# A change to a kernel

A Trainium2 kernel in raw Bass. Each change is traced through the code before it is run; then its result is given, and at the end why.

## The inputs

The reference program's inputs, by name, type and shape:

~~~text
x: float32 [8, 512, 2048]
ctx_4096: float32 [8, 512, 2048]
g_xattn: float32 [1]
g_ffn: float32 [1]
L0_ffn_W_base: float32 [2048, 2048]
L0_ffn_b_base: float32 [2048]
L0_ffn_W_gate: float32 [8, 2048]
L0_ffn_W_thr: float32 [2048]
L0_ffn_b_thr: float32 [1]
L0_ffn_A_w: float32 [8, 16, 2048]
L0_ffn_B_w: float32 [8, 2048, 16]
~~~

## The kernel

This version passes the check below. Parts that the changes do not touch are left out, as marked.

~~~python
import concourse.bass as bass
from concourse import mybir
from contextlib import ExitStack
import numpy as np
B, L, D = 8, 512, 2048
C = 512
HALF = L // 2
NCH = D // C
STEPS = B * NCH
CT = C // 128
TT = L // 128
TOPK = int(2 * np.log(L))
EPS = 1e-5
ROWS = B * L // 128
E, R = 8, 16
KD = D // 128
NG = E * R + E + 1
SCALING = 2.0
MAX_THRESHOLD = 0.125
N_SCALE, W_SCALE = 16.0, 64.0
UP = 256.0
ER, OR, EI, OI = range(4)
W_COLS, V_COLS, P_COLS, O_COLS = 4 * 2 * 128, 4 * 128, 4 * HALF, 4 * 128
# ... lines 24 to 31 left out
        part = (a.astype(np.float32).view(np.uint32) & np.uint32(0xFFFF0000)).view(np.float32)
# ... lines 33 to 35 left out
def dft_tables():
    g = np.arange(128)[None, :].astype(np.float64)
    even, odd, half = 2 * np.pi * 2 * g / L, 2 * np.pi * (2 * g + 1) / L, np.pi
    def forward(at):
        at = at[:, None]
        ei = -np.sin(even * at)
        return np.cos(even * at), np.cos(odd * at), ei, -np.sin(odd * at)
    t = np.arange(HALF).astype(np.float64)
    w = np.stack(forward(t))
    w[EI, :, 0] = np.cos(half * t)
    m = 112 - 16 * (np.arange(128) // 16) + np.arange(128) % 16 + 0.5
    v = np.stack(forward(m))
    v[EI, :, 0] = -np.sin(half * m)
    def by_block(a, rows):
        return a.reshape(a.shape[0], rows, 128, 128).transpose(2, 0, 1, 3).reshape(128, -1)
    p = np.stack([np.cos(even.T * t), np.cos(odd.T * t), -np.sin(even.T * t), -np.sin(odd.T * t)], axis=1) * 2 / L
    p[0, ER] /= 2
    p[0, EI] = np.cos(half * t) / L
    o = np.stack([np.cos(even.T * m), np.cos(odd.T * m), np.sin(even.T * m), np.sin(odd.T * m)], axis=1) * 2 / L
    o[0, ER] /= 2
    o[0, EI] = -np.sin(half * m) / L
    o /= UP
    last = np.zeros((128, 4, 128), np.float32)
    for n, a in enumerate((-2 * v[ER].sum(0), -2 * v[OR].sum(0), -4 * v[ER].sum(0), np.ones(128))):
        a = np.round(a) if n != 1 else a
        high, mid, low = bf16_parts(a)
        for r, part in enumerate((high, high, high, mid, mid, low)):
            last[r, n] = part
    parts = [by_block(v, 1), p.reshape(128, -1), o.reshape(128, -1), np.eye(128),
             last.reshape(128, -1)]
    return np.concatenate(parts, axis=1).astype(np.float32), split16(by_block(w, 2))
# ... lines 67 to 69 left out
def newton(dve, step, done, sqrt_done, sqrt_n, var, std, tmp, mean, scale, bias, factor):
# ... lines 71 to 76 left out
    dve.tensor_tensor(tmp[:, :], tmp[:, :], var[:, :], ALU.mult).then_inc(step, 1)
    dve.wait_ge(step, done + 3)
    dve.tensor_scalar(tmp[:, :], tmp[:, :], -0.5 * factor, 1.5 * factor, ALU.mult, ALU.add).then_inc(step, 1)
    dve.wait_ge(step, done + 4)
    dve.tensor_tensor(scale[:, :], scale[:, :], tmp[:, :], ALU.mult).then_inc(step, 1)
    dve.wait_ge(step, done + 5)
    dve.scalar_tensor_tensor(out=bias[:, :], in0=mean, scalar=-1.0, in1=scale[:, :],
                             op0=ALU.mult, op1=ALU.mult).then_inc(step, 1)
def mirrored_rows(a):
# ... lines 86 to 93 stand in the diff
    x2_rows = nc.dram_tensor("x2_scratch", (ROWS, 128, D), f32, kind="Internal").ap()
    parts = [nc.dram_tensor(n, (2 * B, 2, 128, D), f32, kind="Internal").ap() for n in ("parts_ahead", "parts_behind")]
# ... lines 96 to 100 left out
    with whole:
        def sem(name):
            return whole.enter_context(nc.semaphore(name))
        def keep(name, shape, dt=f32):
            return whole.enter_context(nc.sbuf_tensor(name, shape, dt))
        ident = keep("ident", [128, 128])
        gates_raw = keep("gates_raw", [128, 2])
        gates = keep("gates", [128, 2])
        rows_mem = keep("rows_mem", [128, 4, D])
        b_rows = keep("b_rows", [128, D])
        parts_mem = keep("parts_mem", [128, D * 2 + 148])
        corr_mem = keep("corr_mem", [128, D])
        norm = keep("norm", [128, D])
        ln2_scale, ln2_bias = keep("ln2_scale", [128, 1]), keep("ln2_bias", [128, 1])
        stats, mv_ln2 = keep("stats2", [128, NCH, 6]), keep("mv2", [128, 2])
        var_ln2, std_ln2, tmp_ln2 = keep("var2", [128, 1]), keep("std2", [128, 1]), keep("tmp2", [128, 1])
# ... lines 117 to 129 stand in the diff
            o_tab = table[:, O_AT:I_AT].rearrange("p (a q) -> p a q", a=4)
            xt = rows_mem[:, 0, :].rearrange("p (a c) -> p a c", a=TT)
            qf = rows_mem[:, 1, :].rearrange("p (a c) -> p a c", a=TT)
# ... lines 133 to 156 stand in the diff
            x_stats = sb("x_stats", [128, TT, NCH, 6])
            x_shift = sb("x_shift", [128, TT])
            x_sum, x_sq = sb("x_sum", [128, TT, NCH]), sb("x_sq", [128, TT, NCH])
# ... lines 160 to 174 left out
            out_kept, parts_stored = sem("out_kept"), sem("parts_stored")
# ... lines 176 to 181 left out
            x_normed, q_folded, v_symmed = sem("x_normed"), sem("q_folded"), sem("v_symmed")
            neg_made = sem("neg_made")
            v_joined = sem("v_joined")
            q_made, q_used, v_made, v_copied = sem("q_made"), sem("q_used"), sem("v_made"), sem("v_copied")
# ... lines 186 to 192 left out
            term_made, term_added, out_made = sem("term_made"), sem("term_added"), sem("out_made")
            late_added = sem("late_added")
# ... lines 195 to 202 left out
            def sync_attention(sp):
# ... lines 204 to 242 left out
                sp.dma_start(table[:, P_AT:I_AT], tables[:, P_AT:I_AT]).then_inc(table_loaded, 16)
                sp.dma_start(gates_raw[:, 0:1], g_xattn.to_broadcast([128, 1])).then_inc(gates_loaded, 16)
                sp.dma_start(gates_raw[:, 1:2], g_ffn.to_broadcast([128, 1])).then_inc(gates_loaded, 16)
                load_v(1)
                load_v_last(1)
# ... lines 248 to 254 stand in the diff
                        load_v_last(i + 2)
# ... lines 256 to 258 left out
                    if i + NCH + 2 < STEPS:
# ... lines 260 to 275 stand in the diff
                    sp.wait_ge(xstat_used, STEPS - NCH)
                    sp.wait_ge(parts_stored, 192 * NCH)
                    sp.dma_start(norm[:, :], x_rows[0]).then_inc(first_loaded, 16)
# ... lines 279 to 293 stand in the diff
                def turn_scales():
# ... lines 295 to 297 left out
                    for n in range(2):
                        mm = pe.matmul(bank[7][:, 4 * n:4 * n + 4], order[:, n, :], ln1_rows[:, :, 1 - n::2],
                                       start=True, stop=True)
                    mm.then_inc(ln1_turned, 1)
# ... lines 302 to 326 left out
                def q_spectra(i, four):
                    pe.wait_ge(q_folded, 4 * (i + 1))
                    for half in range(2):
                        pe.wait_ge(v_copied, 4 * i + 3 + half)
                        for row in range(2):
                            mm = pe.matmul(pair(four, half)[:, row, :], v_tab[:, 2 * half + row, :],
# ... lines 333 to 391 left out
                def out_tiles(c, at, four, h):
# ... lines 393 to 399 left out
                    to = pair(four, 1 - h)
                    for part in range(2):
                        for row in range(2):
                            slot = 2 * part + row
                            mm = pe.matmul(to[:, part, :], o_tab[:, slot, :], spec_o[:, h, slot, :],
                                           start=(row == 0), stop=(part == 1 and row == 1))
                        if part == 0:
                            mm = pe.matmul(to[:, 0, :], last_tab[:, 3, :], v_last[:, at, :], start=False, stop=True)
# ... lines 408 to 415 left out
                def step(i, par, phase):
# ... lines 417 to 426 left out
                    if i >= 1:
# ... lines 428 to 434 stand in the diff
                        out_tiles(i - 1, (phase - 1) % NCH, mine, 0)
                steps(pe, step)
            def scalar_attention(act):
                def normalise(i):
                    act.wait_ge(x_loaded, 16 * (i + 1))
                    act.wait_ge(ln1_ready, i // NCH + 1)
                    for t in range(TT):
                        act.activation(xt[:, t, :], xt[:, t, :], ACT.Identity, bias=ln1_bias[:, t:t + 1],
# ... lines 443 to 449 stand in the diff
                    act.wait_ge(v_made, first + 1)
                    act.activation(spec[:, 0:2, :], real[:, 0:1, :].to_broadcast([128, 2, C]), ACT.Copy)
                    act.activation(spec[:, 2, :], real[:, 1, :], ACT.Copy).then_inc(v_copied, 1)
                    act.wait_ge(v_made, first + 2)
                    act.activation(spec[:, 3, :], imag[:, 0, :], ACT.Copy, scale=ei_scale[:, :])
                    act.activation(spec[:, 4, :], imag[:, 1, :], ACT.Copy)
                    act.wait_ge(v_copied, first + 1)
                    act.activation(spec[0:1, 0, :], imag[0:1, 0, :], ACT.Copy).then_inc(v_copied, 1)
# ... lines 458 to 535 left out
                act.wait_ge(gates_loaded, 32)
# ... lines 537 to 549 stand in the diff
                        take_stats(i + NCH + 1, (phase + 1) % NCH)
# ... lines 551 to 558 left out
                    if phase == NCH - 2 and i + NCH + 1 < STEPS:
# ... lines 560 to 565 stand in the diff
                        keep_out(i - 1, mine, 0)
# ... lines 567 to 569 left out
            def vector_attention(dve):
                def split_last():
# ... lines 572 to 574 left out
                    dve.tensor_tensor(last_rest, last_raw, last_split[:, 0, :], ALU.subtract).then_inc(last_step, 1)
# ... lines 576 to 578 left out
                    dve.tensor_tensor(last_rest, last_rest, last_split[:, 1, :], ALU.subtract).then_inc(last_step, 1)
# ... lines 580 to 586 stand in the diff
                        dve.wait_ge(corr_made, i)
                    if i >= 2:
                        dve.wait_ge(term_added, 6 * (i - 1))
                    dve.wait_ge(q_made, 2 * i + 1)
                    dve.tensor_tensor(prod_a[:, 0:2, :], real, k[:, 1:3, :], ALU.mult)
                    dve.tensor_tensor(prod_b[:, 2:4, :], real, k[:, 3:5, :], ALU.mult).then_inc(q_used, 1)
                    dve.wait_ge(q_made, 2 * i + 2)
                    dve.tensor_tensor(prod_b[:, 0:2, :], imag, k[:, 3:5, :], ALU.mult).then_inc(qk_made, 1)
# ... lines 595 to 597 left out
                    dve.tensor_tensor(prod_a[:, 2:4, :], imag, prod_b[:, 2:4, :], ALU.subtract).then_inc(q_used, 1)
                def w_low(c, four):
                    if c >= 1:
                        dve.wait_ge(wspec_made, 4 * c)
                    for y in range(2):
                        dve.wait_ge(w_hi_made, 3 * c + 2 + y)
                        dve.scalar_tensor_tensor(out=wt16[:, 1, 2 * y:2 * y + 2, :], in0=pair(four, y), scalar=UP,
# ... lines 605 to 611 stand in the diff
                            dve.wait_ge(out_made, 2 * c)
# ... lines 613 to 615 left out
                        dve.tensor_tensor(o0r, real, v[:, 1:3, :], ALU.mult).then_inc(term_made, 1)
                        dve.tensor_tensor(term[:, 0], real, v[:, 3:5, :], ALU.mult).then_inc(term_made, 1)
                        dve.tensor_tensor(o1r, real, v1[:, 1:3, :], ALU.mult).then_inc(term_made, 1)
                        dve.tensor_tensor(term[:, 1], real, v1[:, 3:5, :], ALU.mult).then_inc(term_made, 1)
# ... lines 620 to 717 left out
                def step(i, par, phase):
# ... lines 719 to 730 left out
                    if i >= 1:
# ... lines 732 to 738 stand in the diff
                split_last()
                for t in range(TT):
# ... lines 741 to 763 left out
            def gpsimd_attention(pool):
# ... lines 765 to 802 left out
                def step(i, par, phase):
# ... lines 804 to 815 left out
                    if i == 0:
# ... lines 817 to 838 stand in the diff
            def nt(par, part):
                return spare[:, 2 + part] if par else nt_mem[:, part]
            bias = b_rows
            thr_b, out_gate = sb("thr_b", [128, 1]), sb("out_gate", [128, 1])
            logit = sb("logit", [128, NG])
            lmax, esum, erec, wsum, wzero = (sb(n, [128, 1]) for n in ("lmax", "esum", "erec", "wsum", "wzero"))
            thr = sb("thr", [128, 1])
            gate = sb("gate", [128, E])
# ... lines 847 to 876 stand in the diff
            x2_loaded = sem("x2_loaded")
            out_stored = sem("out_stored")
            normed = sem("normed")
# ... lines 880 to 887 left out
            def fleast(i):
                return i if isinstance(i, int) else FLOOP[0]
            def fmost(i):
                return i if isinstance(i, int) else FLOOP[1] - 1
            def tiles(eng, step):
# ... lines 893 to 896 left out
                        step(2 * m + (FLOOP[0] + u), u)
# ... lines 898 to 914 stand in the diff
                    if fleast(i) >= 2:
                        sp.wait_ge(base_made, i - 1)
                    for part, (source, made) in enumerate(((norm_hi, norm_hi_made), (norm_lo, norm_lo_made))):
                        sp.wait_ge(made, i)
                        sp.nop(nofuse=True)
                        sp.dma_start(nt(par, part), source, transpose=True).then_inc(nt_loaded[par], 16)
# ... lines 921 to 926 left out
                def step(i, par):
# ... lines 928 to 930 left out
                    sp.nop(nofuse=True)
# ... lines 932 to 965 stand in the diff
                    if par == 1:
                        pe.wait_ge(nt_loaded[1], 32 * (i // 2 + 1))
                    elif fleast(i) >= 1:
                        pe.wait_ge(nt_loaded[0], 32 * (i // 2))
                    acc = logit_bank[:, 0:NG]
                    for k in range(KD):
                        pe.matmul(acc, nt(par, 0)[:, k, :], ag_hi[:, k, :], start=(k == 0), stop=False)
                        pe.matmul(acc, nt(par, 0)[:, k, :], ag_lo[:, k, :], start=False, stop=False)
                        mm = pe.matmul(acc, nt(par, 1)[:, k, :], ag_hi[:, k, :], start=False, stop=(k == KD - 1))
# ... lines 975 to 980 stand in the diff
                                    pe.wait_ge(out_ready, 4 * (i - 1) + o + 1)
                                mm = pe.matmul(dense[o][:, :], nt(par, part)[:, k, :], w[:, k, o * 512:(o + 1) * 512],
                                               start=(k == 0 and n == 0), stop=False)
                    mm.then_inc(base_made, 1)
                def turn_hw(i):
                    pe.wait_ge(gate_step, GATE_OPS * (i + 1))
                    if fleast(i) >= 1:
# ... lines 988 to 993 stand in the diff
                        cols = slice(o * 512, (o + 1) * 512)
                        pe.matmul(dense[o][:, :], hwt_hi[:, :], b_hi[:, cols], start=False, stop=False)
                        pe.matmul(dense[o][:, :], hwt_hi[:, :], b_lo[:, cols], start=False, stop=False)
                        pe.matmul(dense[o][:, :], hwt_lo[:, :], b_hi[:, cols], start=False, stop=True)\
                          .then_inc(dense_made, 1)
                def step(i, par):
                    base(i, par)
                    turn_hw(i)
# ... lines 1002 to 1010 stand in the diff
                act.activation(std_ln2[:, :], var_ln2[:, :], ACT.Sqrt).then_inc(ln2_sqrt, 1)
            def normalise_rows(act, i):
                act.wait_ge(ln2_step, LN2_OPS * (i + 1))
                act.wait_ge(x2_kept, 16 * (i + 1))
# ... lines 1015 to 1030 stand in the diff
                        act.wait_ge(nt_loaded[1], 32 * ((i - 1) // 2 + 1))
# ... lines 1032 to 1038 stand in the diff
                    if fleast(i) >= 1:
                        act.wait_ge(gate_step, GATE_OPS * i)
                    act.activation(logit[:, :], logit_bank[:, 0:NG], ACT.Copy, scale=DESCALE)\
# ... lines 1042 to 1048 left out
                def hw_hi(i):
                    if fleast(i) >= 1:
                        act.wait_ge(dense_made, 4 * i)
                    act.wait_ge(hw_turned, i + 1)
# ... lines 1053 to 1059 stand in the diff
                        act.wait_ge(norm_lo_made, i - 1)
                    act.nop(nofuse=True)
                    act.dma_start(norm[:, :], x_rows[i]).then_inc(norm_loaded, 16)
# ... lines 1063 to 1065 left out
                def load_sine(i, par):
                    act.wait_ge(formed, 2 * i + 1)
                    act.nop(nofuse=True)
                    act.dma_start(addend, parts[par][i // 2, 1]).then_inc(sine_loaded, 16)
                def keep_x2(i, par):
                    act.wait_ge(formed, 2 * (i + 1))
                    act.nop(nofuse=True)
                    act.dma_start(x2_rows[i], norm[:, :]).then_inc(x2_kept, 16)
                    if fmost(i) + 1 < ROWS:
# ... lines 1075 to 1081 stand in the diff
                    if fmost(i) + 2 < ROWS:
                        load_norm(i + 2)
                        if fleast(i) == 0:
                            hw_hi(i)
                        load_sine(i + 2, par)
# ... lines 1087 to 1103 stand in the diff
                for q in range(NCH):
                    op = dve.bn_stats(stats[:, q, :], norm[:, q * C:(q + 1) * C])
                op.then_inc(ln2_step, 1)
                dve.wait_ge(ln2_step, LN2_OPS * i + 1)
                dve.nop(nofuse=True)
                dve.bn_aggr(mv_ln2[:, :], stats[:, :, :].rearrange("p a b -> p (a b)")).then_inc(ln2_step, 1)
                dve.wait_ge(ln2_step, LN2_OPS * i + 2)
                dve.tensor_scalar(var_ln2[:, :], mv_ln2[:, 1:2], EPS, None, ALU.add).then_inc(ln2_step, 1)
            def scale_rows(dve, i):
                if fleast(i) >= 1:
                    dve.wait_ge(normed, i)
                newton(dve, ln2_step, LN2_OPS * i + 3, ln2_sqrt, i + 1, var_ln2, std_ln2, tmp_ln2, mv_ln2[:, 0:1],
                       ln2_scale, ln2_bias, N_SCALE)
            def vector_dense(dve):
# ... lines 1118 to 1142 left out
                def hw_lo(i):
# ... lines 1144 to 1146 left out
                    dve.tensor_tensor(hwt_lo[:, :], hw_bank[:, 0:128], hwt_hi[:, :], ALU.subtract).then_inc(hwt_lo_made, 1)
                def finish(i, par):
                    dve.wait_ge(bias_added, i + 1)
                    for o in range(4):
                        cols = slice(o * 512, (o + 1) * 512)
                        dve.wait_ge(dense_made, 4 * i + o + 1)
                        dve.scalar_tensor_tensor(out=row[:, cols], in0=dense[o][:, :], scalar=out_gate[:, :],
# ... lines 1154 to 1165 stand in the diff
                dve.tensor_scalar(thr_b[:, :], thr_b[:, :], -1.0, None, ALU.mult).then_inc(bias_ready, 1)
                tiles(dve, step)
            def gpsimd_dense(pool):
                def remainder(i, par):
                    pool.wait_ge(norm_hi_made, i)
                    if par == 0:
                        pool.wait_ge(nt_loaded[1], 32 * ((i - 1) // 2 + 1))
                    elif fleast(i) >= 2:
                        pool.wait_ge(nt_loaded[0], 32 * ((i - 1) // 2))
                    pool.tensor_tensor(norm_lo, norm[:, :], norm_hi, ALU.subtract).then_inc(norm_lo_made, 1)
                def form(i, par):
                    pool.wait_ge(norm_loaded, 32 * i)
                    pool.tensor_tensor(norm[:, :], norm[:, :], addend, ALU.add).then_inc(formed, 1)
# ... lines 1179 to 1191 stand in the diff
                @block.sync
# ... lines 1193 to 1207 left out
                @block.gpsimd
# ... lines 1209 to 1223 stand in the diff
    out = nc.dram_tensor("out_0_dram", (B, L, D), mybir.dt.float32, kind="ExternalOutput").ap()
    flamingo_kernel(nc, *args, out)
    r = _run(nc, [arrays], core_ids=[0])
    return r.results[0]["out_0_dram"]
~~~

## The check

Each version is built for the chip and then run in the instruction-level simulator with its race detector on. The run must end, and the outputs must be finite and agree with the reference within bounds. A version can fail by a data race, a semaphore race, a deadlock, NaN or inf, wrong values, a read of memory that it has not written, or a refusal by the build. The simulator fills memory that was never written with NaN and refuses most reads of bytes that still belong to an earlier tile.

## Change 1, to the kernel above

~~~diff
--- before.py
+++ after.py
@@ -86,8 +86,8 @@
     n, p = np.arange(128) // 16, np.arange(128) % 16
     after, before = 128 + (7 - n) * 16 + p, n * 16 + 15 - p
     return a[:, np.stack([after, 256 + after, before, 256 + before], axis=1), :]
-def flamingo_kernel(nc, x, ctx_v, g_xattn, g_ffn, w_base, b_base, w_gate, w_thr, b_thr, a_w, b_w,
-                    tables, tables16, x_rows_mirrored, v_rows_mirrored, out):
+def flamingo_kernel(nc, x, ctx_v, g_xattn, g_ffn, w_t, b_base, ag_t, b_thr, b_t, x_rows_mirrored, v_rows_mirrored,
+                    tables, tables16, out):
     f32, f16, bf16 = mybir.dt.float32, mybir.dt.float16, mybir.dt.bfloat16
     ALU, ACT, AX = mybir.AluOpType, mybir.ActivationFunctionType, mybir.AxisListType
     ds = bass.ds
@@ -117,13 +117,27 @@
         banks = whole.enter_context(nc.psum_tensor("bank", [128, 8, 512], f32))
         bank = [banks[:, n, :] for n in range(8)]
         b_loaded, first_loaded, formed, x2_kept = sem("b_loaded"), sem("first_loaded"), sem("formed"), sem("x2_kept")
-        row_loaded = [sem(f"row_loaded{n}") for n in range(4)]
+        chunk_loaded = [sem(f"chunk_loaded{n}") for n in range(KD)]
+        ag_loaded, ag_scaled, ag_hi_made, ag_lo_made = sem("ag_loaded"), sem("ag_scaled"), sem("ag_hi_made"), sem("ag_lo_made")
+        b_scaled, b_hi_made, b_lo_made = sem("b_scaled"), sem("b_hi_made"), sem("b_lo_made")
+        chunk_scaled, early_hi, early_lo = sem("chunk_scaled"), sem("early_hi"), sem("early_lo")
+        first_turned, first_hi, first_lo = sem("first_turned"), sem("first_hi"), sem("first_lo")
+        gated = rows_mem[:, 2:4, :].rearrange("p a c -> p (a c)")[:, 0:KD * NG]
         ident_loaded, gates_loaded, gates_ready = sem("ident_loaded"), sem("gates_loaded"), sem("gates_ready")
+        w_rows = w_t.rearrange("(k p) o -> k p o", p=128)
         with ExitStack() as s:
             def sb(name, shape, dt=f32):
                 return s.enter_context(nc.sbuf_tensor(name, shape, dt))
+            spectra = [sb("spectra0", [128, 2, 5, C])]
+            v_odd = sb("v_odd", [128, 2, C])
+            halves = sb("halves", [128, CT, C])
+            prods = sb("prods", [128, 2, 4, C])
+            wt_mem = sb("wt", [128, TT * C])
+            table16 = sb("table16", [128, 2 * W_COLS], f16)
+            spectra.append(sb("spectra1", [128, 2, 5, C]))
+            term = sb("term", [128, 4, 2, C])
+            spec_o = sb("spec_o", [128, 2, 4, C])
             table = sb("table", [128, I_AT])
-            table16 = sb("table16", [128, 2 * W_COLS], f16)
             w_tab = table16[:, :].rearrange("p (h a j g) -> p h a j g", h=2, a=4, j=2)
             v_tab = table[:, 0:P_AT].rearrange("p (a g) -> p a g", a=4)
             p_tab = table[:, P_AT:O_AT].rearrange("p (a q) -> p a q", a=4)
@@ -133,24 +147,17 @@
             q_sym = parts_mem[:, D:2 * D].rearrange("p (a c) -> p a c", a=TT)
             vt = rows_mem[:, 2, :].rearrange("p (a c) -> p a c", a=TT)
             v_sym = rows_mem[:, 3, :].rearrange("p (a c) -> p a c", a=TT)
-            v_odd = sb("v_odd", [128, 2, C])
             v_last = sb("v_last", [LAST_ROWS, 4, C], bf16)
             last_tab = sb("last_tab", [LAST_ROWS, 4, 128], bf16)
             last_split = sb("last_split", [B * D // 256, 3, 256], bf16)
-            spec_v1 = sb("spec_v1", [128, 2, 5, C])
-            spec_v = sb("spec_v", [128, 2, 5, C])
-            prods = sb("prods", [128, 2, 4, C])
+            spec_v1, spec_v = ([spectra[n][:, which] for n in range(2)] for which in range(2))
             prod_a = prods[:, 0]
             prod_b = prods[:, 1]
-            halves = sb("halves", [128, CT, C])
             odd_part = halves[:, :, 0:HALF]
             corr = corr_mem[:, :].rearrange("p (a c) -> p a c", a=CT)
             top = sb("top", [128, CT, 16])
             neg_max, w_sum, w_inv = sb("neg_max", [128, CT]), sb("w_sum", [128, CT]), sb("w_inv", [128, CT])
-            wt_mem = sb("wt", [128, TT * C])
             wt16 = wt_mem[:, :].bitcast(f16).rearrange("p (h a c) -> p h a c", h=2, a=TT)
-            spec_o = sb("spec_o", [128, 2, 4, C])
-            term = sb("term", [128, 4, 2, C])
             ei_scale = sb("ei_scale", [128, 1])
             kept = parts_mem[:, 0:D].rearrange("p (h a c) -> p h a c", h=2, a=2)
             xstat = norm[:, :].rearrange("p (a c) -> p a c", a=TT)
@@ -248,7 +255,6 @@
                 load_stats(NCH)
                 load_x(1)
                 sp.dma_start(table16[:, :], tables16).then_inc(table16_loaded, 16)
-                b_view = b_rows[:, :].rearrange("p (n e r) -> p n e r", e=E, r=R)
                 def step(i, par, phase):
                     if i + 2 < STEPS:
                         load_v(i + 2)
@@ -260,16 +266,25 @@
                         load_stats(i + NCH + 2)
                     if 1 <= i and i + 2 < STEPS:
                         load_x(i + 2)
-                    if NCH <= i < NCH + E:
-                        e = i - NCH
-                        sp.dma_start(b_view[:, :, e, :], b_w[e].rearrange("(n p) r -> p n r", p=128)).then_inc(b_loaded, 16)
+                    if i == NCH:
+                        sp.dma_start(b_rows[:, :], b_t).then_inc(b_loaded, 16)
                     if i == STEPS - 2:
                         first_tile()
+                        sp.wait_ge(v_symmed, 2 * STEPS)
+                        sp.wait_ge(v_joined, 2 * STEPS)
+                        sp.wait_ge(v_made, 4 * STEPS)
+                        sp.dma_start(gated, ag_t.rearrange("p k c -> p (k c)")).then_inc(ag_loaded, 16)
                     if i == STEPS - 1:
                         sp.wait_ge(formed, 2)
                         sp.dma_start(x2_rows[0], norm[:, :]).then_inc(x2_kept, 16)
-                        for m in range(4):
-                            early_weights(m)
+                        for n in range(4):
+                            if n == 2:
+                                sp.wait_ge(ag_lo_made, 1)
+                            sp.dma_start(rows_mem[:, n, :], w_rows[n]).then_inc(chunk_loaded[n], 16)
+                    if i == STEPS:
+                        sp.wait_ge(late_added, 3)
+                        for n in range(4, 8):
+                            sp.dma_start(chunk_place(n), w_rows[n]).then_inc(chunk_loaded[n], 16)
                     if i >= 1:
                         store(i - 1)
                 def first_tile():
@@ -279,15 +294,6 @@
                     sp.wait_ge(q_folded, 4 * STEPS)
                     for n in range(2):
                         sp.dma_start(rows_mem[:, n, :], parts[0][0, n]).then_inc(first_loaded, 16)
-                def early_weights(m):
-                    if m <= 1:
-                        sp.wait_ge(formed, 2)
-                    elif m == 2:
-                        sp.wait_ge(v_symmed, 2 * STEPS)
-                        sp.wait_ge(v_joined, 2 * STEPS)
-                    else:
-                        sp.wait_ge(v_made, 4 * STEPS)
-                    sp.dma_start(rows_mem[:, m, :], w_base[m * 128:(m + 1) * 128, :]).then_inc(row_loaded[m], 16)
                 for i in range(STEPS + 1):
                     step(i, i % 2, i % NCH)
             def tensor_attention(pe):
@@ -428,7 +434,7 @@
                         out_tiles(i - 1, (phase - 1) % NCH, mine, 1)
                         if i == STEPS:
                             pe.wait_ge(term_made, 12 * STEPS)
-                            turn_weights(pe, 0)
+                            turn_first(pe)
                     if i + 1 < STEPS:
                         q_spectra(i + 1, other)
                     if i >= 1:
@@ -443,7 +449,7 @@
                                        scale=ln1_scale[:, t:t + 1]).then_inc(x_normed, 1)
                 def copy_v(n, par, four, whole_v):
                     real, imag = pair(four, 0), pair(four, 1)
-                    spec = (spec_v if whole_v else spec_v1)[:, par]
+                    spec = (spec_v if whole_v else spec_v1)[par]
                     first = 4 * n + 2 * whole_v
                     if not whole_v and n >= 2:
                         act.wait_ge(term_made, 12 * (n - 1))
@@ -537,13 +543,28 @@
                 act.activation(gates[:, :], gates_raw[:, :], ACT.Tanh).then_inc(gates_ready, 1)
                 act.wait_ge(gates_ready, 1)
                 take_stats(NCH, 0)
+                def scale(place, loaded, count, scaled, n):
+                    act.wait_ge(loaded, count)
+                    act.activation(place, place, ACT.Copy, scale=W_SCALE).then_inc(scaled, 1)
+                    act.wait_ge(scaled, n)
+                def early_chunk(n):
+                    act.activation(w_hi[:, n, :], chunk_place(n), ACT.Copy).then_inc(early_hi, 1)
                 def step(i, par, phase):
                     mine, other = X(par), X(1 - par)
                     if i >= 1:
                         copy_w(i - 1, other)
+                    if i == STEPS - 1:
+                        scale(gated, ag_loaded, 16, ag_scaled, 1)
+                        act.wait_ge(q_made, 2 * STEPS)
+                        act.activation(ag_hi.rearrange("p k c -> p (k c)"), gated, ACT.Copy).then_inc(ag_hi_made, 1)
+                        scale(b_rows[:, :], b_loaded, 16, b_scaled, 1)
                     if i == STEPS:
                         deviation_rows(act, 0)
+                        early_chunk(0)
                         normalise_rows(act, 0)
+                        for n in range(1, 4):
+                            scale(chunk_place(n), chunk_loaded[n], 16, chunk_scaled, n + 1)
+                            early_chunk(n)
                     if i + 1 < STEPS:
                         normalise(i + 1)
                     if 1 <= i and i + NCH + 1 < STEPS:
@@ -560,6 +581,10 @@
                         deviation(i // NCH + 1)
                     if i >= 1:
                         keep_out(i - 1, mine, 1)
+                    if i == STEPS - 1:
+                        scale(chunk_place(0), chunk_loaded[0], 16, chunk_scaled, 1)
+                    if i == STEPS:
+                        first_high(act)
                     if i < STEPS:
                         scale_w(i)
                     if i >= 1:
@@ -580,7 +605,7 @@
                     dve.wait_ge(last_step, 4)
                     dve.tensor_copy(last_split[:, 2, :], last_rest).then_inc(last_step, 1)
                 def q_times_k(i, par, four):
-                    k = spec_v[:, par]
+                    k = spec_v[par]
                     real, imag = pair(four, 0), pair(four, 1)
                     dve.wait_ge(v_copied, 4 * (i + 1))
                     if i >= 1:
@@ -605,7 +630,7 @@
                                                  in1=wt16[:, 0, 2 * y:2 * y + 2, :], op0=ALU.mult, op1=ALU.subtract)\
                             .then_inc(w_lo_made, 1)
                 def w_times_v(c, par, mine, other, y):
-                    v, v1 = spec_v[:, par], spec_v1[:, par]
+                    v, v1 = spec_v[par], spec_v1[par]
                     o0r, o0i, o1r, o1i = spec_o[:, 0, 0:2, :], spec_o[:, 0, 2:4, :], spec_o[:, 1, 0:2, :], spec_o[:, 1, 2:4, :]
                     if y == 0:
                         if c >= 1:
@@ -732,7 +757,7 @@
                         w_times_v(i - 1, 1 - par, mine, other, 1)
                     if i == STEPS:
                         late_sums(i - 1)
-                        weights_lo(dve, 0, 2)
+                        first_low(dve)
                     if i < STEPS:
                         largest(i, mine)
                         select(i, i // NCH + 1 if more else None)
@@ -817,22 +842,37 @@
                         join_v(1)
                     if i + 1 < STEPS:
                         halve_q(pool, i + 1)
+                    if i == STEPS:
+                        early_low(pool, 0)
                     if i >= 1:
                         sum_wv(i - 1, 0, 3)
                     if i + 1 < STEPS:
                         fold_q(pool, i + 1)
                     if 1 <= i < STEPS:
                         sum_wv(i - 1, 3, 6)
+                    if i == STEPS - 1:
+                        pool.wait_ge(ag_hi_made, 1)
+                        pool.tensor_tensor(ag_lo.rearrange("p k c -> p (k c)"), gated, ag_hi.rearrange("p k c -> p (k c)"),
+                                           ALU.subtract).then_inc(ag_lo_made, 1)
+                    if i == STEPS:
+                        pool.wait_ge(late_added, 3)
+                        for n in range(1, 4):
+                            early_low(pool, n)
                 steps(pool, step)
         with ExitStack() as s:
             def sb(name, shape, dt=f32):
                 return s.enter_context(nc.sbuf_tensor(name, shape, dt))
-            w_hi, w_lo = sb("w_hi", [128, KD, D], f16), sb("w_lo", [128, KD, D], f16)
+            w_parts = sb("w_parts", [128, KD, 2, D], f16)
+            w_hi, w_lo = w_parts[:, :, 0, :], w_parts[:, :, 1, :]
+            def chunk_place(n):
+                if n < 4 or n in (13, 15):
+                    return rows_mem[:, n if n < 4 else 0, :]
+                return w_parts[:, 15 if n == 14 else n + 3].rearrange("p a c -> p (a c)").bitcast(f32)
             parts16, corr16 = parts_mem[:, :].bitcast(f16), corr_mem[:, :].bitcast(f16)
-            nt_mem = parts16[:, 0:2 * D].rearrange("p (a k t) -> p a k t", a=2, k=KD)
+            nt_mem = corr16.rearrange("p (a k t) -> p a k t", a=2, k=KD)
             ag_hi, ag_lo = (parts16[:, 2 * D + n * KD * NG:2 * D + (n + 1) * KD * NG].rearrange("p (k c) -> p k c", k=KD)
                             for n in range(2))
-            b_hi, b_lo = corr16[:, 0:D], corr16[:, D:2 * D]
+            b_hi, b_lo = parts16[:, 0:D], parts16[:, D:2 * D]
             row, addend = rows_mem[:, 0, :], rows_mem[:, 1, :]
             spare = rows_mem[:, 2:4, :].rearrange("p a c -> p (a c)").bitcast(f16).rearrange("p (a k t) -> p a k t", a=4, k=KD)
             norm_hi, norm_lo = (spare[:, a].rearrange("p k t -> p (k t)") for a in range(2))
@@ -847,30 +887,11 @@
             hw = sb("hw", [128, E * R])
             hwt_hi, hwt_lo = sb("hwt_hi", [128, 128], f16), sb("hwt_lo", [128, 128], f16)
             small_loaded = sem("small_loaded")
-            wt_made, wt_hi, wt_lo = sem("wt_made"), sem("wt_hi"), sem("wt_lo")
+            wt_hi, wt_lo = sem("wt_hi"), sem("wt_lo")
             ln2_step, ln2_sqrt, bias_ready = sem("ln2_step"), sem("ln2_sqrt"), sem("bias_ready")
-            NW = D // 128
-            JOBS = NW + 4
-            FIRST_TILE = JOBS - 1
             DESCALE = 1.0 / (N_SCALE * W_SCALE)
-            def weight_row(n):
-                return rows_mem[:, (n - 1) % 4, :]
-            def weight_target(n, h, part):
-                if n == 0:
-                    return (b_hi, b_lo)[part][:, 1024 * h:1024 * (h + 1)].rearrange("p (k c) -> p k c", k=8)
-                if n <= NW:
-                    return (w_hi, w_lo)[part][:, 8 * h:8 * h + 8, (n - 1) * 128:n * 128]
-                if n == FIRST_TILE:
-                    return nt_mem[:, part, 8 * h:8 * h + 8, :]
-                t = (ag_hi, ag_lo)[part]
-                return t[:, 8 * h:8 * h + 8, 0:128] if n == NW + 1 else t[:, 8 * h:8 * h + 8, 128:NG]
-            def weight_banks(n, h):
-                at = 2 * (2 + h) if n <= 1 else 2 * ((2 * n + h) % 4)
-                if n == NW + 2:
-                    return bank[at][:, 0:8 * 16].rearrange("p (k c) -> p k c", k=8)[:, :, 0:E + 1]
-                return banks[:, at:at + 2, :].rearrange("p b (k c) -> p (b k) c", k=4)
-            def weight_scale(n):
-                return 1.0 if n == FIRST_TILE else W_SCALE
+            def first_banks(h):
+                return banks[:, 4 + 2 * h:6 + 2 * h, :].rearrange("p b (k c) -> p (b k) c", k=4)
             nt_loaded = [sem("nt_loaded0"), sem("nt_loaded1")]
             norm_hi_made, norm_lo_made = sem("norm_hi_made"), sem("norm_lo_made")
             norm_loaded, sine_loaded = sem("norm_loaded"), sem("sine_loaded")
@@ -898,17 +919,15 @@
                 for i in range(FLOOP[1], ROWS):
                     step(i, i % 2)
             def sync_dense(sp):
-                for m in range(4, NW + 2):
-                    n = m + 1
-                    sp.wait_ge(wt_made, 2 * (n - 3))
-                    to, loaded = weight_row(n), row_loaded[m % 4]
-                    if n <= NW:
-                        sp.dma_start(to, w_base[m * 128:(m + 1) * 128, :]).then_inc(loaded, 16)
-                    elif n == NW + 1:
-                        sp.dma_start(to, a_w.rearrange("e r d -> (e r) d")).then_inc(loaded, 16)
-                    else:
-                        sp.dma_start(to[0:E, :], w_gate).then_inc(loaded, 16)
-                        sp.dma_start(to[E:E + 1, :], w_thr.rearrange("(a n) -> a n", a=1)).then_inc(loaded, 16)
+                sp.wait_ge(out_made, 2 * STEPS)
+                for n in range(8, 13):
+                    sp.dma_start(chunk_place(n), w_rows[n]).then_inc(chunk_loaded[n], 16)
+                sp.wait_ge(early_lo, 1)
+                sp.dma_start(chunk_place(13), w_rows[13]).then_inc(chunk_loaded[13], 16)
+                for n in (14, 15):
+                    sp.wait_ge(wt_lo, n - 5)
+                    sp.dma_start(chunk_place(n), w_rows[n]).then_inc(chunk_loaded[n], 16)
+                sp.wait_ge(b_lo_made, 1)
                 sp.dma_start(bias[:, :], b_base.rearrange("(a n) -> a n", a=1).to_broadcast([128, D])).then_inc(small_loaded, 16)
                 sp.dma_start(thr_b[:, :], b_thr.to_broadcast([128, 1])).then_inc(small_loaded, 16)
                 def turn(i, par):
@@ -932,34 +951,32 @@
                     sp.dma_start(out_rows[i], row).then_inc(out_stored, 16)
                     if fmost(i) + 1 < ROWS:
                         load(i + 1)
-                sp.wait_ge(wt_made, 2 * JOBS)
+                sp.wait_ge(wt_lo, KD - 4)
                 load(0)
                 for i in range(ROWS):
                     step(i, i % 2)
                 sp.wait_ge(out_stored, 16 * ROWS)
-            def turn_weights(pe, n):
-                if n == 0:
-                    pe.wait_ge(b_loaded, 16 * E)
-                elif n == FIRST_TILE:
-                    pe.wait_ge(normed, 1)
-                else:
-                    m = n - 1
-                    pe.wait_ge(row_loaded[m % 4], 16 * (m // 4 + 1) + (16 if n == NW + 2 else 0))
-                if n == 2:
-                    pe.wait_ge(out_kept, 2 * STEPS)
-                rows = E + 1 if n == NW + 2 else 128
-                source = b_rows if n == 0 else norm if n == FIRST_TILE else weight_row(n)
+            def turn_first(pe):
+                pe.wait_ge(normed, 1)
                 for h in range(2):
-                    if n == 1 or n >= 3:
-                        pe.wait_ge(wt_lo, h + 1 if n == 1 else 2 * (n - 2) + h + 1)
-                    view = weight_banks(n, h)
                     for k in range(8):
                         d = (8 * h + k) * 128
-                        mm = pe.transpose(view[:, k, :], source[0:rows, d:d + 128], ident[0:rows, 0:rows])
-                    mm.then_inc(wt_made, 1)
+                        mm = pe.transpose(first_banks(h)[:, k, :], norm[:, d:d + 128], ident[:, :])
+                    mm.then_inc(first_turned, 1)
+            def first_high(act):
+                for h in range(2):
+                    act.wait_ge(first_turned, h + 1)
+                    act.activation(nt_mem[:, 0, 8 * h:8 * h + 8, :], first_banks(h), ACT.Copy).then_inc(first_hi, 1)
+            def first_low(dve):
+                for h in range(2):
+                    dve.wait_ge(first_hi, h + 1)
+                    dve.scalar_tensor_tensor(out=nt_mem[:, 1, 8 * h:8 * h + 8, :], in0=first_banks(h), scalar=1.0,
+                                             in1=nt_mem[:, 0, 8 * h:8 * h + 8, :], op0=ALU.mult, op1=ALU.subtract)\
+                       .then_inc(first_lo, 1)
+            def early_low(pool, n):
+                pool.wait_ge(early_hi, n + 1)
+                pool.tensor_tensor(w_lo[:, n, :], chunk_place(n), w_hi[:, n, :], ALU.subtract).then_inc(early_lo, 1)
             def tensor_dense(pe):
-                for n in range(1, JOBS):
-                    turn_weights(pe, n)
                 def logits(i, par):
                     if fleast(i) >= 1:
                         pe.wait_ge(logits_copied, i)
@@ -975,6 +992,10 @@
                     mm.then_inc(logits_made, 1)
                 def base(i, par):
                     for k in range(KD):
+                        if fmost(i) == 0 and k < 4:
+                            pe.wait_ge(early_lo, k + 1)
+                        elif fmost(i) == 0:
+                            pe.wait_ge(wt_lo, k - 3)
                         for n, (part, w) in enumerate(((0, w_hi), (0, w_lo), (1, w_hi))):
                             for o in range(4):
                                 if k == 0 and n == 0 and fleast(i) >= 1:
@@ -988,6 +1009,8 @@
                         pe.wait_ge(hwt_lo_made, i)
                     pe.transpose(hw_bank[:, 0:128], hw[:, :], ident[:, :]).then_inc(hw_turned, 1)
                 def experts(i):
+                    if fmost(i) == 0:
+                        pe.wait_ge(b_lo_made, 1)
                     pe.wait_ge(hwt_hi_made, i + 1)
                     pe.wait_ge(hwt_lo_made, i + 1)
                     for o in range(4):
@@ -1002,9 +1025,10 @@
                     if fmost(i) + 1 < ROWS:
                         logits(i + 1, 1 - par)
                     experts(i)
-                pe.wait_ge(wt_hi, 2 * JOBS)
-                pe.wait_ge(wt_lo, 2 * JOBS)
+                pe.wait_ge(ag_lo_made, 1)
+                pe.wait_ge(first_lo, 2)
                 logits(0, 0)
+                pe.wait_ge(out_kept, 2 * STEPS)
                 tiles(pe, step)
             def deviation_rows(act, i):
                 act.wait_ge(ln2_step, LN2_OPS * i + 3)
@@ -1015,16 +1039,14 @@
                 act.activation(norm[:, :], norm[:, :], ACT.Identity, bias=ln2_bias[:, :],
                                scale=ln2_scale[:, :]).then_inc(normed, 1)
             def scalar_dense(act):
-                def weights_hi(first, last):
-                    for g in range(first, last):
-                        act.wait_ge(wt_made, g + 1)
-                        if g == 2:
-                            act.wait_ge(out_made, 2 * STEPS)
-                        if g == 2 * (NW + 1):
-                            act.wait_ge(parts_stored, 192 * STEPS)
-                            act.wait_ge(formed, 2)
-                        act.activation(weight_target(g // 2, g % 2, 0), weight_banks(g // 2, g % 2), ACT.Copy,
-                                       scale=weight_scale(g // 2)).then_inc(wt_hi, 1)
+                def high(n):
+                    act.wait_ge(chunk_loaded[n], 16)
+                    if n >= 7:
+                        act.wait_ge(wt_lo, 11 if n == 15 else n - 6)
+                    act.activation(w_hi[:, n, :], chunk_place(n), ACT.Copy, scale=W_SCALE).then_inc(wt_hi, 1)
+                def high_b():
+                    act.wait_ge(parts_stored, 192 * STEPS)
+                    act.activation(b_hi, b_rows[:, :], ACT.Copy).then_inc(b_hi_made, 1)
                 def rounded(i, par):
                     act.wait_ge(normed, i + 1)
                     if par == 0:
@@ -1032,7 +1054,7 @@
                     elif fleast(i) >= 2:
                         act.wait_ge(nt_loaded[0], 32 * ((i - 1) // 2))
                     else:
-                        act.wait_ge(wt_made, 2 * (NW + 3))
+                        act.wait_ge(early_lo, 4)
                     act.activation(norm_hi, norm[:, :], ACT.Copy).then_inc(norm_hi_made, 1)
                 def gating(i):
                     act.wait_ge(logits_made, i + 1)
@@ -1053,7 +1075,8 @@
                     act.activation(hwt_hi[:, :], hw_bank[:, 0:128], ACT.Copy).then_inc(hwt_hi_made, 1)
                 def load_norm(i):
                     if fleast(i) == 1:
-                        act.wait_ge(wt_made, 2 * JOBS)
+                        act.wait_ge(first_turned, 2)
+                        act.wait_ge(early_lo, 2)
                         load_cosine(i, 1)
                     else:
                         act.wait_ge(norm_hi_made, i - 1)
@@ -1075,7 +1098,7 @@
                         load_cosine(i + 1, 1 - par)
                 def step(i, par):
                     gating(i)
-                    if fmost(i) + 1 < ROWS:
+                    if fleast(i) >= 1 and fmost(i) + 1 < ROWS:
                         deviation_rows(act, i + 1)
                         normalise_rows(act, i + 1)
                         rounded(i + 1, 1 - par)
@@ -1087,17 +1110,22 @@
                         keep_x2(i + 2, par)
                     if fleast(i) >= 1:
                         hw_hi(i)
-                weights_hi(0, 2 * JOBS)
                 load_norm(1)
+                for n in range(4, 8):
+                    high(n)
                 load_sine(1, 1)
+                for n in range(8, 12):
+                    high(n)
+                high_b()
                 keep_x2(1, 1)
+                high(12)
+                deviation_rows(act, 1)
+                high(13)
+                normalise_rows(act, 1)
+                rounded(1, 1)
+                high(14)
+                high(15)
                 tiles(act, step)
-            def weights_lo(dve, first, last):
-                for g in range(first, last):
-                    dve.wait_ge(wt_hi, g + 1)
-                    dve.scalar_tensor_tensor(out=weight_target(g // 2, g % 2, 1), in0=weight_banks(g // 2, g % 2),
-                                             scalar=weight_scale(g // 2), in1=weight_target(g // 2, g % 2, 0), op0=ALU.mult,
-                                             op1=ALU.subtract).then_inc(wt_lo, 1)
             def moments(dve, i):
                 dve.wait_ge(formed, 2 * (i + 1))
                 dve.nop(nofuse=True)
@@ -1154,12 +1182,22 @@
                                                  in1=row[:, cols], op0=ALU.mult, op1=ALU.add).then_inc(out_ready, 1)
                 def step(i, par):
                     gating(i)
-                    if fmost(i) + 1 < ROWS:
+                    if fleast(i) >= 1 and fmost(i) + 1 < ROWS:
                         moments(dve, i + 1)
                         scale_rows(dve, i + 1)
                     hw_lo(i)
                     finish(i, par)
-                weights_lo(dve, 2, 2 * JOBS)
+                def low(n):
+                    dve.wait_ge(wt_hi, n - 3)
+                    dve.scalar_tensor_tensor(out=w_lo[:, n, :], in0=chunk_place(n), scalar=W_SCALE, in1=w_hi[:, n, :],
+                                             op0=ALU.mult, op1=ALU.subtract).then_inc(wt_lo, 1)
+                for n in range(4, 12):
+                    low(n)
+                moments(dve, 1)
+                low(12)
+                scale_rows(dve, 1)
+                for n in range(13, 16):
+                    low(n)
                 dve.wait_ge(small_loaded, 32)
                 dve.tensor_scalar(bias[:, :], bias[:, :], gates[:, 1:2], None, ALU.mult).then_inc(bias_ready, 1)
                 dve.tensor_scalar(out_gate[:, :], gates[:, 1:2], DESCALE, None, ALU.mult).then_inc(bias_ready, 1)
@@ -1179,13 +1217,16 @@
                     pool.wait_ge(sine_loaded, 16 * i)
                     pool.tensor_tensor(norm[:, :], norm[:, :], addend, (ALU.subtract, ALU.add)[par]).then_inc(formed, 1)
                 def step(i, par):
-                    if fmost(i) + 1 < ROWS:
+                    if fleast(i) >= 1 and fmost(i) + 1 < ROWS:
                         remainder(i + 1, 1 - par)
                     pool.wait_ge(x2_loaded, 16 * (i + 1))
                     pool.tensor_tensor(row, row, bias[:, :], ALU.add).then_inc(bias_added, 1)
                     if fmost(i) + 2 < ROWS:
                         form(i + 2, par)
                 form(1, 1)
+                pool.wait_ge(b_hi_made, 1)
+                pool.tensor_tensor(b_lo, b_rows[:, :], b_hi, ALU.subtract).then_inc(b_lo_made, 1)
+                remainder(1, 1)
                 pool.wait_ge(bias_ready, 3)
                 tiles(pool, step)
             with nc.Block() as block:
@@ -1209,15 +1250,20 @@
                 def _(pool):
                     gpsimd_attention(pool)
                     gpsimd_dense(pool)
-_INS = ['x', 'ctx_4096', 'g_xattn', 'g_ffn', 'L0_ffn_W_base', 'L0_ffn_b_base', 'L0_ffn_W_gate', 'L0_ffn_W_thr',
-        'L0_ffn_b_thr', 'L0_ffn_A_w', 'L0_ffn_B_w']
+def laid_out(inputs):
+    of = {n: np.asarray(inputs["L0_ffn_" + n]) for n in ("W_base", "W_gate", "W_thr", "A_w", "B_w")}
+    gated = np.concatenate([of["A_w"].reshape(E * R, D), of["W_gate"], of["W_thr"][None, :]], axis=0)
+    return [("x", inputs["x"]), ("ctx", inputs["ctx_4096"]), ("g_xattn", inputs["g_xattn"]), ("g_ffn", inputs["g_ffn"]),
+            ("w_t", of["W_base"].T), ("b_base", inputs["L0_ffn_b_base"]),
+            ("ag_t", gated.T.reshape(KD, 128, NG).transpose(1, 0, 2)), ("b_thr", inputs["L0_ffn_b_thr"]),
+            ("b_t", of["B_w"].transpose(0, 2, 1).reshape(E * R, D)),
+            ("x_mirrored", mirrored_rows(inputs["x"])), ("ctx_mirrored", mirrored_rows(inputs["ctx_4096"]))]
 def kernel(**inputs):
     import concourse.bacc as _bacc
     from concourse.bass_utils import run_bass_kernel_spmd as _run
     nc = _bacc.Bacc("TRN2", target_bir_lowering=False, num_devices=1)
     arrays, args = {}, []
-    for name, a in [(n, inputs[n]) for n in _INS] + list(zip(("tables", "tables16"), dft_tables())) + \
-            [("x_mirrored", mirrored_rows(inputs["x"])), ("ctx_mirrored", mirrored_rows(inputs["ctx_4096"]))]:
+    for name, a in laid_out(inputs) + list(zip(("tables", "tables16"), dft_tables())):
         a = np.ascontiguousarray(a)
         arrays[f"in_{name}_dram"] = a
         args.append(nc.dram_tensor(f"in_{name}_dram", a.shape, mybir.dt.from_np(a.dtype), kind="ExternalInput").ap())
~~~

### Trace

1. The diff in order.
 - The argument list is reordered, with `w_t`, `ag_t` and `b_t` laid out on the host.
 - Semaphores `chunk_loaded[16]`, `ag_*`, `b_*`, `chunk_scaled`, `early_*` and `first_*` are new, and `gated` is a view of `rows_mem[:, 2:4]`.
 - The attention SBUF order changes and `spec_v`, `spec_v1` become lists.
 - SP: `b_t` is loaded at i = 4, `ag_t` at 30, chunks 0-3 at 31, chunks 4-7 at 32, and 8-15 in `sync_dense`.
 - PE: `turn_first` replaces the weight transposes.
 - ACT, DVE, Pool: early chunks, `high`/`low`, `high_b`, and row 1 is prepared before the tile loop.
 - `w_parts` interleaves hi and lo; `nt_mem` moves to `corr16`, `b_hi`/`b_lo` to `parts16`.

2. Host order. `laid_out` gives x, ctx, g_xattn, g_ffn, w_t, b_base, ag_t, b_thr, b_t, x_mirrored, ctx_mirrored, then the tables. The signature has the same order. `w_rows[k]` puts input row 128k+p on partition p, as `w[:, k, o*512:...]` contracts. `b_t` row e*16+r matches hw's E*R columns. Values agree.

3. Byte map per partition. spectra0 0-20480, v_odd to 24576, halves to 32768, prods to 49152, wt to 57344, table16 to 61440, spectra1 to 81920, term to 98304, spec_o to 114688, table to 122880, then small tables. `w_parts[:, k]` is 8192k to 8192(k+1). It totals 131072 bytes, equal to the old `w_hi` plus `w_lo`, so space does not grow.

4. Kept memory. `parts_mem` holds 4244 words, 8488 f16. `ag_lo` ends at 4096 + 2*2192 = 8480, inside. `gated` needs 2192 of 4096 words. `nt_mem` needs 4096 f16, exactly `corr_mem`.

5. Can the `ag_t` load overwrite a live vt or v_sym? SP waits `v_symmed` 64, `v_joined` 64, `v_made` 128. Can those waits hang at i = 30, before `store(29)`? `q_spectra(31)` is issued in PE's step 30 and waits `v_copied` 4*31+3, so V(31) is finished by then. `keep_out(29)` needs only the store of 28, which SP issued in its step 29. No cycle.

6. `ag_hi` lies over q_sym. ACT waits `q_made` 64, which is past the last `q_spectra`. Pool waits `ag_hi_made` for `ag_lo`. Chunks 2 and 3 go over `gated` only after `ag_lo_made` 1, and that Pool op reads both `gated` and `ag_hi`. Closed. Pool reaches it in step 31 after `sum_wv(30, 3, 6)`, which does not need `store(30)`.

7. Chunks 0 and 1 replace the first tile's addends after `formed` 2. ACT scales chunk 0 in place with a wait on `chunk_scaled` before rereading. The two-instruction hazard is covered by `act.wait_ge(scaled, n)`.

8. Early chunks 0-3 cover bytes 0-32768. Is spectra0 still read? Item 31 has par 1 and uses spectra1; item 30's last read is `w_times_v(30, ..., 1)` in DVE step 31, followed by `select(31)`. ACT's first op of step 32 is `copy_w(31)`, whose source depends on `scale_w(31)` and so on that select. It also follows that select's reads of halves. v_odd was last needed for V(31). `early_chunk` comes later on ACT, and Pool follows through `early_hi`.

9. `turn_first` uses banks 4,5 then 6,7, the banks the former job 0 used at the same place, after `term_made` 384 and `normed` 1. ACT takes a half after `first_turned` h+1 and DVE after `first_hi` h+1, so no bank has two engines at once. ACT order is keep_out half 1, `first_high`, keep_out half 0, matching PE's `out_tiles` 1, `turn_first`, `out_tiles` 0. No deadlock.

10. Chunks 4-7 land in `w_parts` 7-10, bytes 57344-90112: table16, spectra1, term[0:2]. The gate is `late_added` 3. DVE's late sums follow its `w_times_v(31)`, so table16 and spectra1 are idle. Does Pool's `sum_wv(31, 0, 3)` still read term[0] when chunk 7 arrives? The bodies of `late_sums` and `sum_wv`, which would show it, are left out. This place stays open, with nothing printed against it.

11. Chunks 8-12 land in indices 11-15, bytes 90112-131072. `sp.wait_ge(out_made, 2 * STEPS)` precedes them, so the last matmuls from spec_o, o_tab and last_tab have finished, and with them every sum into spec_o.

12. Recycling. `high(7)` writes region 7, which held chunk 4; it waits `wt_lo` 1, `low(4)`. `high(12)` waits 6, `low(9)`, whose chunk was in region 12. `high(14)` waits 8, `low(11)`. `high(15)` waits 11, `low(14)`; region 15 held chunk 14. DMA 14 waits 9, `low(12)`; DMA 15 waits 10, `low(13)`; DMA 13 waits `early_lo` 1, and chunk 0 was then read by both. `load(0)` waits 12, `low(15)`. Every count is exact.

13. Row 1. `load_norm(1)` waits `first_turned` 2 and `early_lo` 2, which frees norm and the addend row. `rounded(1, 1)` takes the else branch, `early_lo` 4, so rows 2 and 3 are free for norm_hi and, through `norm_hi_made`, for norm_lo and the transposed copy. The transposes stay on SP alone, so they are one crossbar stream; the Trainium skill's DMA page asks that transposes of different streams be serialized.

14. Tail deadlock. ACT: high 4-7, sine, 8-11, `high_b`, keep, 12, deviation, 13, normalise, rounded, 14, 15. DVE: low 4-11, `moments(1)`, 12, `scale_rows(1)`, 13-15. `moments` needs `formed` 4, which needs only the sine load. `low(12)` needs `high(12)`, deviation needs `moments`, and `scale_rows` needs deviation. `high(15)` needs DMA 15, which needs `low(13)`. `small_loaded` needs `b_lo_made`, which follows `form(1, 1)` and `high_b`. It all advances.

15. `b_hi` goes over kept after `parts_stored` 192*32, and bias overwrites `b_rows` only after `b_lo_made`. PE's `experts(0)` waits `b_lo_made`.

16. PE start. `logits(0, 0)` waits `ag_lo_made` and `first_lo` 2, so nt_mem is complete and banks 4-7 are free. `out_kept` 64 comes after it and before the dense banks are written. The line that defines `logit_bank` is left out; banks 4-7 would be safe. `base(0)` waits `early_lo` k+1 or `wt_lo` k-3; k = 4 gives 1 and k = 15 gives 12, both right.

17. Forecast: no definite fault found. The riskiest access is chunk 7 over term[0:2], guarded by `sp.wait_ge(late_added, 3)`, with the logit bank behind it. If it fails, a data race there is likeliest; a pass is expected.

Verdict before the run: it passes the check (chance of passing: 71 in 100).

### Result

The version passed the check. It also gave the right result on a Trainium2 chip.

## Why change 1 passed

A near version failed with a data race:

~~~text
RaceCondition: Single-core race (core 0)
WRITE(w_parts_again) without proper synchronization with prior op READ(w_parts) which is DVE instruction #1434, but this WRITE is only synchronized with DVE instructions through #1431.
[cut]
~~~

From that version to this one:

~~~diff
--- before.py
+++ after.py
@@ -126,11 +126,4 @@
         ident_loaded, gates_loaded, gates_ready = sem("ident_loaded"), sem("gates_loaded"), sem("gates_ready")
         w_rows = w_t.rearrange("(k p) o -> k p o", p=128)
-        held = ExitStack()
-        w_parts = held.enter_context(nc.sbuf_tensor("w_parts", [128, KD, 2, D], f16))
-        held.close()
-        def chunk_place(n):
-            if n < 4 or n in (13, 15):
-                return rows_mem[:, n if n < 4 else 0, :]
-            return w_parts[:, 15 if n == 14 else n + 3].rearrange("p a c -> p (a c)").bitcast(f32)
         with ExitStack() as s:
             def sb(name, shape, dt=f32):
@@ -870,6 +863,10 @@
             def sb(name, shape, dt=f32):
                 return s.enter_context(nc.sbuf_tensor(name, shape, dt))
-            w_again = sb("w_parts_again", [128, KD, 2, D], f16)
-            w_hi, w_lo = w_again[:, :, 0, :], w_again[:, :, 1, :]
+            w_parts = sb("w_parts", [128, KD, 2, D], f16)
+            w_hi, w_lo = w_parts[:, :, 0, :], w_parts[:, :, 1, :]
+            def chunk_place(n):
+                if n < 4 or n in (13, 15):
+                    return rows_mem[:, n if n < 4 else 0, :]
+                return w_parts[:, 15 if n == 14 else n + 3].rearrange("p a c -> p (a c)").bitcast(f32)
             parts16, corr16 = parts_mem[:, :].bitcast(f16), corr_mem[:, :].bitcast(f16)
             nt_mem = corr16.rearrange("p (a k t) -> p a k t", a=2, k=KD)
@@ -1045,4 +1042,6 @@
                 def high(n):
                     act.wait_ge(chunk_loaded[n], 16)
+                    if n >= 7:
+                        act.wait_ge(wt_lo, 11 if n == 15 else n - 6)
                     act.activation(w_hi[:, n, :], chunk_place(n), ACT.Copy, scale=W_SCALE).then_inc(wt_hi, 1)
                 def high_b():
~~~

The place most easily broken is the recycling of `w_parts`. Chunk n (4 to 12) is loaded as f32 into index n + 3, and index n + 3 is also the final home of `w_hi` and `w_lo` for chunk n + 3. So `high(7)` on ACT writes over half of raw chunk 4, which `low(4)` on DVE must still read. `act.wait_ge(wt_lo, 11 if n == 15 else n - 6)` closes this. It gives 1 for n = 7, the increment of `low(4)`, and 8 for n = 14, that of `low(11)`. For n = 15 it gives 11, `low(14)`, because chunk 14 sits at index 15.

The near version lacks that wait. `chunk_loaded[7]` orders the load, and nothing printed orders `high(7)` after `low(4)`. The message reports a WRITE through `w_parts_again` against a DVE READ of `w_parts`. The two names were separate allocations that the kernel used as the same bytes. It gives DVE #1434 as the read and #1431 as the last one synchronized. The writer is not named; `high(7)` against `low(4)` is likely. The rule, that a write over bytes another engine reads needs proper synchronization with that read, comes from the message; the Trainium skill's architecture page agrees that engines synchronize only through semaphores. Damage on a chip from the near version was not run.

The trace in hindsight. The forecast was right. Step 12 decided it: its counts 1, 6, 8 and 11 for `high`, and 9, 10 and 12 for the loads, recount correctly. Step 14 is false in "needs only the sine load": `formed` 4 also needs `norm_loaded` 32, by `pool.wait_ge(norm_loaded, 32 * i)`; the order still advances. Step 17 put chunk 7 over `term` ahead of the recycling that the near version broke. Step 5 on `keep_out(29)`, step 10 on `late_sums` and `sum_wv`, step 11 on the sums before `out_made`, and step 16 on `logit_bank` rest on left-out lines or a guess. The simulator run settles those doubts for the simulator, and the separate chip run gave the right result.

To carry over. When raw input is staged in slots that later hold converted output, find for each output write the last reader of the raw data there and check that a wait counts that reader's increment, including any slot that breaks the index pattern.
